# A change to a kernel

A Trainium2 kernel in raw Bass for eight cores. Each change is traced through the code before it is run; then its result is given, and at the end why.

## The inputs

From the reference program:

~~~python
kernel_name = 'mk_sandwich_d1_jaxref_1024_9a4362'
~~~

The reference program's inputs, by name, type and shape, before any split over the cores:

~~~text
L0_attn_x: float32 [8, 4096, 1024]
L0_attn_W_qkv: float32 [1024, 3072]
L0_attn_W_o: float32 [1024, 1024]
L0_ffn_w1: float32 [4096, 1024]
L0_ffn_b1: float32 [4096]
L0_ffn_w2: float32 [1024, 4096]
L0_ffn_b2: float32 [1024]
L0_ffn_gamma: float32 [1024]
L0_ffn_beta: float32 [1024]
~~~

## The kernel

This version passes the check below. Parts that the changes do not touch are left out, as marked.

~~~python
import numpy as np
import contextlib
import concourse.bass as bass
import concourse.mybir as mybir
from concourse.bass_utils import run_bass_kernel_spmd
F32 = mybir.dt.float32
BF16 = mybir.dt.bfloat16
FP8 = mybir.dt.float8e4
I32 = mybir.dt.int32
AF = mybir.ActivationFunctionType
ALU = mybir.AluOpType
AX = mybir.AxisListType
M32 = 12582912.0
EPS = 1e-5
D = 1024
HID = 4096
NWP = 32
def build(NT=4096):
    T = NT // 128
    assert T == 32
    nc = bass.Bass("TRN2", target_bir_lowering=False)
    x_h = nc.dram_tensor("x", [NT, D], F32, kind="ExternalInput").ap()
    wqkv_h = nc.dram_tensor("w_qkv", [D, 3 * D], F32, kind="ExternalInput").ap()
    wo_h = nc.dram_tensor("w_o", [D, D], F32, kind="ExternalInput").ap()
    w1_h = nc.dram_tensor("w1", [HID, D], F32, kind="ExternalInput").ap()
    b1_h = nc.dram_tensor("b1", [1, HID], F32, kind="ExternalInput").ap()
    w2_h = nc.dram_tensor("w2", [D, HID], F32, kind="ExternalInput").ap()
    b2_h = nc.dram_tensor("b2", [1, D], F32, kind="ExternalInput").ap()
    gamma_h = nc.dram_tensor("gamma", [1, D], F32, kind="ExternalInput").ap()
    beta_h = nc.dram_tensor("beta", [1, D], F32, kind="ExternalInput").ap()
    out_h = nc.dram_tensor("out", [NT, D], F32, kind="ExternalOutput").ap()
    x1_h = nc.dram_tensor("x1s", [NT, D], F32, kind="Internal").ap()
    es = contextlib.ExitStack()
    SB_BYTES = 212768
    arena = es.enter_context(nc.sbuf_tensor("arena", [128, SB_BYTES // 4], F32))
    base = (nc.sbuf_base - SB_BYTES + 31) // 32 * 32
    def at(name, off, shape, dt):
        return nc.alloc_sbuf_tensor_at(name, [128] + shape, dt, offset=base + off).ap()
    O_WQKV = 0
    O_WO = O_WQKV + 49152
    O_W1 = O_WO + 16384
    O_W2 = O_W1 + 32768
    O_X = O_W2 + 32768
    O_H1T = O_X + 16384
    O_H1F = O_H1T + 4096
    O_KT = O_H1F + 4096
    O_KF = O_KT + 4096
    O_QF = O_KF + 4096
    O_QT = O_QF + 4096
    O_V = O_QT + 2048
    O_Y = O_V + 2048
    O_SBD = O_Y + 2048
    O_SC = O_SBD + 2048
    O_KSQ = O_SC + 4096
    O_JUNK = O_KSQ + 4096
    O_PC = O_JUNK + 1024
    O_LT = O_PC + 16384
    O_WQT = O_LT + 4096
    O_MASK = O_WQT + 2048
    O_ONES = O_MASK + 256
    O_B1R = O_ONES + 512
    O_ST = O_B1R + 2048
    assert O_ST + 2048 <= SB_BYTES
    wqkv = at("wqkv", O_WQKV, [8, 3072], BF16)
    wo = at("wo", O_WO, [8, 1024], BF16)
    w1p = at("w1p", O_W1, [4, HID], BF16)
    w1q = w1p.bitcast(FP8).rearrange("p b (n e) -> p b n e", e=2)
    w2p = at("w2p", O_W2, [16, D], BF16)
    w2q = w2p.bitcast(FP8).rearrange("p b (n e) -> p b n e", e=2)
    kst = at("kst", O_W1, [8, 1024], F32)
    wost = at("wost", O_W2, [8, 1024], F32)
    xs = at("xs", O_X, [4, 1024], F32)
    h1t = at("h1t", O_H1T, [2, 1024], BF16)
    h1f = at("h1f", O_H1F, [2, 8, 128], BF16)
    kt = at("kt", O_KT, [2, 1024], BF16)
    kf = at("kf", O_KF, [2, 8, 128], BF16)
    qf = at("qf", O_QF, [2, 8, 128], BF16)
    qt = at("qt", O_QT, [1024], BF16)
    vt = at("vt", O_V, [1024], BF16)
    yf = at("yf", O_Y, [8, 128], BF16)
    sbd = at("sbd", O_SBD, [8, 128], BF16)
    scT = at("scT", O_SC, [2, 8, 128], BF16)
    ksq = at("ksq", O_KSQ, [1024], F32)
    junk = at("junk", O_JUNK, [512], BF16)
    pc = at("pc", O_PC, [4, 1024], F32)
    lt = at("lt", O_LT, [2, 1024], BF16)
    wqtp = at("wqtp", O_WQT, [2, 512], BF16)
    wqt = wqtp.bitcast(FP8).rearrange("p i (n e) -> p i n e", e=2)
    mask = at("mask", O_MASK, [128], BF16)
    ones = at("ones", O_ONES, [128], F32)
    b1r = at("b1r", O_B1R, [1024], BF16)
    st = at("st", O_ST, [512], F32)
    iid = at("iid", O_KSQ, [128], I32)
# ... lines 94 to 100 left out
    zb = at("zb", O_WQKV + 40960, [2, 1024], F32)
    gam = at("gam", O_PC, [1024], F32)
    bet = at("bet", O_PC + 4096, [1024], F32)
    b2b = at("b2b", O_PC + 8192, [1024], F32)
    h4 = at("h4", O_PC + 12288, [1024], F32)
    xq1t = [at("xq1t0", O_LT, [1152], BF16), at("xq1t1", O_KSQ, [1152], BF16)]
    xq1f = [at("xq1f0", O_H1T, [9, 128], BF16), at("xq1f1", O_H1F, [9, 128], BF16)]
    _sc = [0]
    def cols(n):
        a = _sc[0]
        _sc[0] += n
        assert _sc[0] <= 512
        return st[:, a:a + n]
    epsv, eps2v = cols(1), cols(1)
    bn1, mv1, sd1, r1, nb1 = cols(12), cols(4), cols(2), cols(2), cols(2)
# ... lines 116 to 120 left out
    acc1, acc2, tot = cols(NWP), cols(NWP), cols(2)
    wm, wms, th, nth = cols(2), cols(2), cols(2), cols(2)
# ... lines 123 to 125 left out
    def c1(ap, i):
        return ap[:, i:i + 1]
    PP = [es.enter_context(nc.psum_tensor(f"pp{i}", [128, 1024], F32)) for i in range(3)]
    PZ = es.enter_context(nc.psum_tensor("pz", [128, 1024], F32))
    PM = PZ[:, 0:512]
    PSS = PZ[:, 512:1024]
    def nK(t):
        return 0 if t == 0 else 3 + 7 * (t - 1)
    def nQ(t):
        return 1 if t == 0 else 3 + 7 * (t - 1) + 3
    def nV(t):
        return 2 if t == 0 else 3 + 7 * (t - 1) + 5
    def nSC(t, g):
        return 3 + 7 * t + 1 + g
    def nY(t):
        return 3 + 7 * t + 4
    def nWO(t):
        return 3 + 7 * t + 6
    def nF(t, s):
        if t == 0:
            return 3 + 7 * (T - 1) + (0, 3, 5, 7)[s]
        return 3 + 7 * T + 1 + 4 * (t - 1) + s
    def pair(n):
        return PP[n % 3]
    def half(n, h):
        return PP[n % 3][:, h * 512:(h + 1) * 512]
    def sem(name):
        return es.enter_context(nc.semaphore(name))
    s_fr = [sem(f"pair_emptied{i}") for i in range(3)]
    def emptied(n, h=1):
        return 2 * (n // 3) + 1 + h
    def before(n, h=1):
        return 2 * (n // 3) - 1 + h
# ... lines 159 to 163 left out
    s_qld, s_vld = sem("wq_loaded"), sem("wv_loaded")
    s_kc, s_osum, s_oc = sem("wk_centred"), sem("wo_summed"), sem("wo_centred")
# ... lines 166 to 170 left out
    s_sd2, s_bn3, s_sd3 = sem("ln2_sd"), sem("ln3_stats"), sem("ln3_sd")
    s_ksq, s_ksr, s_ksd = sem("k_squares"), sem("k_sums"), sem("k_sd")
    s_h1tp = [sem(f"h1_transposed{i}") for i in range(2)]
    s_ktp = [sem(f"k_transposed{i}") for i in range(2)]
    s_qtp = [sem(f"q_transposed{i}") for i in range(2)]
    s_K, s_Q, s_V = sem("pe_k"), sem("pe_q"), sem("pe_v")
    s_sc, s_Y, s_upd, s_wo = sem("pe_scores"), sem("pe_y"), sem("pe_state"), sem("pe_wo")
    s_S = sem("state_out")
    s_wld = [sem(f"piece_loaded{i}") for i in range(4)]
    s_abs, s_lt, s_q = sem("piece_summed"), sem("piece_lt"), sem("piece_quantized")
    s_wtp = [sem(f"piece_transposed{i}") for i in range(2)]
    s_tot, s_mm, s_th = sem("w_total"), sem("pe_w_mean"), sem("w_threshold")
    s_gbl = [sem(f"affine_loaded{i}") for i in range(3)]
    s_xq1 = sem("xq1")
    s_xq1tp = [sem(f"xq1_transposed{i}") for i in range(2)]
    s_f1, s_f2 = sem("pe_ffn1"), sem("pe_ffn2")
    s_xq2 = sem("xq2")
    s_xq2tp = [sem(f"xq2_transposed{i}") for i in range(4)]
    s_z, s_bn5, s_sd5, s_r5, s_zn, s_out = (sem("z_out"), sem("ln5_stats"), sem("ln5_sd"),
                                            sem("ln5_r"), sem("zn"), sem("out_ready"))
    plan = [[] for _ in range(T)]
    todo = ([("sum", 0, j) for j in range(NWP)], [("sum", 1, j) for j in range(NWP)],
            [("quant", 0, j) for j in range(NWP)] + [("quant", 1, j) for j in range(NWP)])
    for i in range(T):
        if i < 8:
            plan[i] = todo[0][4 * i:4 * i + 4]
        elif i < 16:
            plan[i] = todo[1][4 * (i - 8):4 * (i - 8) + 4] + todo[2][2 * (i - 9):2 * (i - 8)] * (i >= 9)
        else:
            plan[i] = todo[2][14 + 4 * (i - 16):18 + 4 * (i - 16)]
    pieces = [p for row in plan for p in row]
    assert len(pieces) == 4 * NWP
    place = {p: q for q, p in enumerate(pieces)}
    nsum = [sum(1 for p in pieces[:q] if p[0] == "sum") for q in range(len(pieces))]
    nqua = [sum(1 for p in pieces[:q] if p[0] == "quant") for q in range(len(pieces))]
    def piece_src(p):
        j = p[2]
        if p[1] == 0:
            return w1_h[j * 128:(j + 1) * 128, :]
        return (w2_h[(j // 4) * 128:(j // 4 + 1) * 128, :]
                .rearrange("p (e b n) -> p e b n", e=2, b=4)[:, :, j % 4, :])
    es.enter_context(nc.Block())
    def pe_program(PE):
        def proj(u, n, c0, sem_done):
            hf = h1f[:, u % 2]
            for h in range(2):
                if before(n, h) > 0:
                    PE.wait_ge(s_fr[n % 3], before(n, h))
                for kk in range(8):
                    if u == 0 and c0 == 1024 and h == 0:
                        PE.wait_ge(s_kc, kk + 1)
                    mi = PE.matmul(half(n, h), lhsT=hf[:, kk, :],
                                   rhs=wqkv[:, kk, c0 + h * 512:c0 + (h + 1) * 512],
                                   start=(kk == 0), stop=(kk == 7))
                mi.then_inc(sem_done, 1)
        def scores(t, g):
            n = nSC(t, g)
            PE.wait_ge(s_fr[n % 3], before(n))
            for h in range(8 * g, 8 * g + 8):
                par, j = h % 2, h // 2
                a = par * 512 + (j - 4 * g) * 128
                mi = PE.matmul(pair(n)[:, a:a + 128],
                               lhsT=kf[par * 64:par * 64 + 64, t % 2, j, :],
                               rhs=qf[par * 64:par * 64 + 64, t % 2, j, :],
                               start=True, stop=True, tile_position=(par * 64, 0),
                               skip_group_check=True)
            mi.then_inc(s_sc, 1)
        def attend(t):
            n = nY(t)
            PE.wait_ge(s_fr[n % 3], before(n))
            if t == 0:
                PE.wait_ge(s_S0, 1)
            else:
                PE.wait_ge(s_S, 2 * t)
            for j in range(8):
                PE.matmul(pair(n)[:, j * 128:(j + 1) * 128], lhsT=sbd[:, j, :],
                          rhs=qf[:, t % 2, j, :], start=(j % 4 == 0), stop=False,
                          skip_group_check=True)
            PE.wait_ge(s_fr[nV(t) % 3], emptied(nV(t)))
            for g in range(2):
                PE.wait_ge(s_fr[nSC(t, g) % 3], emptied(nSC(t, g)))
                for h in range(8 * g, 8 * g + 8):
                    par, j = h % 2, h // 2
                    mi = PE.matmul(pair(n)[par * 64:par * 64 + 64, j * 128:(j + 1) * 128],
                                   lhsT=vt[:, h * 64:(h + 1) * 64], rhs=scT[:, par, j, :],
                                   start=False, stop=True, tile_position=(0, par * 64),
                                   skip_group_check=True)
                mi.then_inc(s_Y, 1)
        def state(t):
            for h in range(16):
                par, j = h % 2, h // 2
                mi = PE.matmul(PSS[par * 64:par * 64 + 64, j * 64:(j + 1) * 64],
                               lhsT=kt[:, t % 2, h * 64:(h + 1) * 64],
                               rhs=vt[:, h * 64:(h + 1) * 64],
                               start=(t == 0 and h < 2), stop=True,
                               tile_position=(0, par * 64), skip_group_check=True)
            mi.then_inc(s_upd, 1)
        def out_proj(t):
            n = nWO(t)
            PE.wait_ge(s_fr[nY(t) % 3], emptied(nY(t)))
            for h in range(2):
                PE.wait_ge(s_fr[n % 3], before(n, h))
                for kk in range(8):
                    if t == 0 and h == 0:
                        PE.wait_ge(s_oc, kk + 1)
                    mi = PE.matmul(half(n, h), lhsT=yf[:, kk, :],
                                   rhs=wo[:, kk, h * 512:(h + 1) * 512],
                                   start=(kk == 0), stop=(kk == 7))
                mi.then_inc(s_wo, 1)
        def ffn1(t, slabs):
            xf = xq1f[t % 2]
            if 0 in slabs:
                PE.wait_ge(s_xq1tp[t % 2], 16 * (t // 2 + 1))
            for s in slabs:
                n = nF(t, s)
                PE.wait_ge(s_fr[n % 3], before(n))
                for h in range(2):
                    b = 2 * s + h
                    g = b % 4
                    PE.matmul(half(n, h), lhsT=xf[32 * g:32 * g + 4, 8, :],
                              rhs=b1r[32 * g:32 * g + 4, (b // 4) * 512:(b // 4) * 512 + 512],
                              start=True, stop=False, tile_position=(32 * g, 0),
                              skip_group_check=True)
            for s in slabs:
                n = nF(t, s)
                for h in range(2):
                    c0 = (2 * s + h) * 512
                    for kk in range(8):
                        mi = PE.matmul(half(n, h), lhsT=xf[:, kk, :],
                                       rhs=w1q[:, kk % 4, c0:c0 + 512, kk // 4],
                                       start=False, stop=(kk == 7), skip_group_check=True)
                mi.then_inc(s_f1, 1)
        def ffn2(t):
            for h in range(2):
                if t >= 1:
                    PE.wait_ge(s_z, 2 * (t - 1) + h + 1)
                for kk in range(32):
                    if h == 0 and kk % 8 == 0:
                        PE.wait_ge(s_xq2tp[kk // 8], 16 * (t + 1))
                    mi = PE.matmul(PZ[:, h * 512:(h + 1) * 512], lhsT=xq2f[:, t % 2, kk, :],
                                   rhs=w2q[:, kk % 16, h * 512:(h + 1) * 512, kk // 16],
                                   start=(kk == 0), stop=(kk == 31))
                mi.then_inc(s_f2, 1)
        PE.wait_ge(s_cst, 1)
        for i in range(-1, T):
            t, u = i, i + 1
            if u < T:
                PE.wait_ge(s_h1tp[u % 2], 16 * (u // 2 + 1))
                proj(u, nK(u), 1024, s_K)
            else:
                PE.wait_ge(s_wtp[0], 16 * NWP)
                PE.wait_ge(s_wtp[1], 16 * NWP)
                PE.wait_ge(s_b1r, 16 * 16)
                ffn1(0, [0])
            if t >= 0:
                PE.wait_ge(s_ktp[t % 2], 16 * (t // 2 + 1))
                PE.wait_ge(s_qtp[t % 2], 16 * (t // 2 + 1))
                scores(t, 0)
                scores(t, 1)
            if u < T:
                if u == 0:
                    PE.wait_ge(s_qld, 16)
                proj(u, nQ(u), 0, s_Q)
            else:
                ffn1(0, [1])
            if t >= 0:
                attend(t)
                if t < T - 1:
                    state(t)
            if u < T:
                if u == 0:
                    PE.wait_ge(s_vld, 16)
                proj(u, nV(u), 2048, s_V)
            else:
                ffn1(0, [2])
            if i in (8, 16):
                k = i // 8 - 1
                PE.wait_ge(s_tot, k + 1)
                PE.matmul(PM[:, k:k + 1], lhsT=ones[:], rhs=c1(tot, k), start=True,
                          stop=True, skip_group_check=True).then_inc(s_mm, 1)
            if t >= 0:
                out_proj(t)
        ffn1(0, [3])
        for t in range(T):
            if t + 1 < T:
                ffn1(t + 1, [0, 1])
                ffn1(t + 1, [2, 3])
            ffn2(t)
    def dve_program(V):
        def ln1(t):
            xb = xs[:, t % 4]
            V.wait_ge(s_xld[t % 4], 16 * (t // 4 + 1))
            V.bn_stats(out=bn1[:, 0:6], in_=xb[:, 0:512])
            V.bn_stats(out=bn1[:, 6:12], in_=xb[:, 512:1024])
            V.drain()
            V.bn_aggr(out=mv1[:, 2 * (t % 2):2 * (t % 2) + 2], in_=bn1[:]).then_inc(s_bn1, 1)
        def ln1_r(t):
            p = t % 2
            V.wait_ge(s_sd1, t + 1)
            V.reciprocal(out=c1(r1, p), in_=c1(sd1, p))
            V.drain()
            V.tensor_scalar(out=c1(nb1, p), in0=c1(mv1, 2 * p), scalar1=c1(r1, p),
                            scalar2=-1.0, op0=ALU.mult, op1=ALU.mult).then_inc(s_r1, 1)
        def x1(t):
            n = nWO(t)
            xb = xs[:, t % 4]
            V.wait_ge(s_sd2, t + 1)
            V.reciprocal(out=r2, in_=c1(sd2, t % 2))
            V.drain()
            for h in range(2):
                V.scalar_tensor_tensor(out=xb[:, h * 512:(h + 1) * 512], in0=half(n, h),
                                       scalar=r2, in1=xb[:, h * 512:(h + 1) * 512],
                                       op0=ALU.mult, op1=ALU.add).then_inc(s_fr[n % 3], 1)
        def ln3(t):
            xb = xs[:, t % 4]
            V.drain()
            V.bn_stats(out=bn3[:, 0:6], in_=xb[:, 0:512])
            V.bn_stats(out=bn3[:, 6:12], in_=xb[:, 512:1024])
            V.drain()
            V.bn_aggr(out=mv3[:, 2 * t:2 * t + 2], in_=bn3[:]).then_inc(s_bn3, 1)
        def masks(t):
            if t >= 1:
                V.wait_ge(s_Y, 2 * t)
            for g in range(2):
                n = nSC(t, g)
                V.wait_ge(s_sc, 2 * t + g + 1)
                V.tensor_tensor(
                    out=scT[:, :, 4 * g:4 * g + 4, :],
                    in0=pair(n).rearrange("p (a j n) -> p a j n", a=2, j=4),
                    in1=mask[:].unsqueeze(1).unsqueeze(1).broadcast_to([128, 2, 4, 128]),
                    op=ALU.mult).then_inc(s_fr[n % 3], 2)
        def k_sums(t):
            V.wait_ge(s_ksq, t + 1)
            V.tensor_reduce(out=khs, in_=ksq[:].rearrange("p (h e) -> p h e", e=64),
                            axis=AX.X, op=ALU.add).then_inc(s_ksr, 1)
        def v_scaled(t):
            n = nV(t)
            V.wait_ge(s_ksd, t + 1)
            V.reciprocal(out=rk, in_=ksd)
            V.drain()
            V.wait_ge(s_V, 2 * t + 2)
            V.tensor_tensor(out=vt[:].rearrange("p (h e) -> p h e", e=64),
                            in0=pair(n).rearrange("p (h e) -> p h e", e=64),
                            in1=rk.unsqueeze(-1).broadcast_to([128, 16, 64]),
                            op=ALU.mult).then_inc(s_fr[n % 3], 2)
        def quant_piece(p):
            q = place[p]
            j = nqua[q]
            V.wait_ge(s_lt, j + 1)
            if j >= 2:
                V.wait_ge(s_wtp[j % 2], 16 * (j // 2))
            V.scalar_tensor_tensor(out=wqt[:, j % 2].rearrange("p n e -> p e n"),
                                   in0=pc[:, q % 4].rearrange("p (e n) -> p e n", e=2),
                                   scalar=c1(th, p[1]),
                                   in1=lt[:, j % 2].rearrange("p (e n) -> p e n", e=2),
                                   op0=ALU.is_gt, op1=ALU.subtract,
                                   saturate=False).then_inc(s_q, 1)
        def w_total(k):
            V.wait_ge(s_abs, NWP * (k + 1))
            V.tensor_reduce(out=c1(tot, k), in_=(acc1, acc2)[k], axis=AX.X,
                            op=ALU.add).then_inc(s_tot, 1)
        def w_threshold(k):
            V.wait_ge(s_mm, k + 1)
            V.tensor_scalar(out=c1(wm, k), in0=PM[:, k:k + 1], scalar1=1.0 / (D * HID),
                            scalar2=EPS, op0=ALU.mult, op1=ALU.max)
            V.drain()
            V.tensor_scalar(out=c1(wms, k), in0=c1(wm, k), scalar1=1.0 / 127.0,
                            scalar2=None, op0=ALU.mult)
            V.tensor_scalar(out=c1(th, k), in0=c1(wm, k), scalar1=0.5, scalar2=None,
                            op0=ALU.mult)
            V.tensor_scalar(out=c1(nth, k), in0=c1(wm, k), scalar1=-0.5, scalar2=None,
                            op0=ALU.mult)
            V.drain().then_inc(s_th, 1)
        def front_a(t):
            V.wait_ge(s_xld[t % 4], 16 * ((T + t) // 4 + 1))
            if t == 0:
                V.wait_ge(s_gbl[0], 16)
                V.wait_ge(s_gbl[1], 16)
            if t < 2:
                V.memset(xq1t[t][:, 1024:1152], 0.0)
            V.scalar_tensor_tensor(out=h4[:], in0=xs[:, t % 4], scalar=c1(mv3, 2 * t),
                                   in1=gam[:], op0=ALU.subtract, op1=ALU.mult)
            V.drain()
            V.scalar_tensor_tensor(out=h4[:], in0=h4[:], scalar=c1(c3, t), in1=bet[:],
                                   op0=ALU.mult, op1=ALU.add)
# ... lines 456 to 482 left out
        def absmax(t, s):
            n = nF(t, s)
            V.wait_ge(s_fr[n % 3], emptied(n))
            V.tensor_reduce(out=c1(amq, s), in_=gsb[:, s * 1024:(s + 1) * 1024], axis=AX.X,
                            op=ALU.max, apply_absolute_value=True)
# ... lines 488 to 523 left out
        def ln5_r(t):
            p = t % 2
            V.wait_ge(s_sd5, t + 1)
            V.reciprocal(out=c1(r5, p), in_=c1(sd5, p))
            V.drain()
            V.tensor_scalar(out=c1(nb5, p), in0=c1(mv5, 2 * p), scalar1=c1(r5, p),
                            scalar2=-1.0, op0=ALU.mult, op1=ALU.mult).then_inc(s_r5, 1)
        def final(t):
            V.wait_ge(s_zn, t + 1)
            V.tensor_tensor(out=xs[:, t % 4], in0=zb[:, t % 2], in1=xs[:, t % 4],
                            op=ALU.add).then_inc(s_out, 1)
# ... lines 535 to 540 left out
        V.tensor_scalar(out=mask[:], in0=iid[:], scalar1=0, scalar2=None, op0=ALU.is_ge)
# ... lines 542 to 556 left out
        V.tensor_copy(out=b1hi[:], in_=b1w[:])
        V.drain()
        V.tensor_tensor(out=b1lo[:], in0=b1w[:], in1=b1hi[:], op=ALU.subtract)
        V.drain().then_inc(s_b1s, 1)
        for i in range(-1, T + 1):
# ... lines 562 to 564 left out
            if 0 <= t - 1 < T:
                x1(t - 1)
            if f < T:
                ln1_r(f)
            if 0 <= t - 1 < T:
                ln3(t - 1)
            if t == 8 or t == 16:
                w_total(t // 8 - 1)
            if t == 9 or t == 17:
                w_threshold(t // 8 - 1)
            if 0 <= t < T:
                if t == 0:
                    V.wait_ge(s_b1r, 16 * 16)
                    V.memset(sbd[:], 0.0).then_inc(s_S0, 1)
                masks(t)
            if u < T:
                k_sums(u)
            if 0 <= t - 1 < T:
                V.wait_ge(s_sd3, t)
                V.reciprocal(out=c1(c3, t - 1), in_=c1(sd3, (t - 1) % 2))
            now = [p for p in plan[t] if p[0] == "quant"] if 0 <= t < T else []
            for p in now[:2]:
                quant_piece(p)
            if u < T:
                v_scaled(u)
            for p in now[2:]:
                quant_piece(p)
            if T - 2 <= t < T:
                front_a(f - T)
# ... lines 594 to 617 left out
    def act_program(A):
        def ln1_sd(t):
            p = t % 2
            A.wait_ge(s_bn1, t + 1)
            A.activation(out=c1(sd1, p), in_=c1(mv1, 2 * p + 1), func=AF.Sqrt,
                         bias=epsv).then_inc(s_sd1, 1)
        def h1(t):
            A.wait_ge(s_r1, t + 1)
            if t >= 2:
                A.wait_ge(s_h1tp[t % 2], 16 * (t // 2))
            A.activation(out=h1t[:, t % 2], in_=xs[:, t % 4], func=AF.Identity,
                         scale=c1(r1, t % 2), bias=c1(nb1, t % 2)).then_inc(s_h1, 1)
        def ln2_sd(t):
            n = nWO(t)
            A.wait_ge(s_wo, 2 * t + 1)
            A.activation(out=junk[:], in_=half(n, 0), func=AF.Square, accum_out=c1(ssq, 0))
            A.drain()
            A.activation(out=b0, in_=c1(ssq, 0), func=AF.Identity, scale=1.0 / D, bias=epsv)
            A.wait_ge(s_wo, 2 * t + 2)
            A.activation(out=junk[:], in_=half(n, 1), func=AF.Square, accum_out=c1(ssq, 1))
            A.drain()
            A.activation(out=c1(sd2, t % 2), in_=c1(ssq, 1), func=AF.Sqrt, scale=1.0 / D,
                         bias=b0).then_inc(s_sd2, 1)
        def ln3_sd(t):
            A.wait_ge(s_bn3, t + 1)
            A.activation(out=c1(sd3, t % 2), in_=c1(mv3, 2 * t + 1), func=AF.Sqrt,
                         scale=1.0 + EPS, bias=eps2v).then_inc(s_sd3, 1)
        def k_out(t):
            n = nK(t)
            if t >= 2:
                A.wait_ge(s_upd, t - 1)
                A.wait_ge(s_ktp[t % 2], 16 * (t // 2))
            for h in range(2):
                A.wait_ge(s_K, 2 * t + h + 1)
                A.copy(out=kt[:, t % 2, h * 512:(h + 1) * 512],
                       in_=half(n, h)).then_inc(s_fr[n % 3], 1)
            A.drain()
            if t >= 1:
                A.wait_ge(s_ksr, t)
            A.activation(out=ksq[:], in_=kt[:, t % 2], func=AF.Square).then_inc(s_ksq, 1)
        def q_out(t):
            n = nQ(t)
            if t >= 1:
                A.wait_ge(s_qtp[(t - 1) % 2], 16 * ((t - 1) // 2 + 1))
            for h in range(2):
                A.wait_ge(s_Q, 2 * t + h + 1)
                A.copy(out=qt[:, h * 512:(h + 1) * 512],
                       in_=half(n, h)).then_inc(s_fr[n % 3], 1)
        def k_sd(t):
            A.wait_ge(s_ksr, t + 1)
            A.activation(out=ksd, in_=khs, func=AF.Sqrt, scale=1.0 / 64,
                         bias=epsv).then_inc(s_ksd, 1)
        def y_out(t):
            n = nY(t)
            for h in range(2):
                A.wait_ge(s_Y, 2 * t + h + 1)
                A.copy(out=yf[:, 4 * h:4 * h + 4, :],
                       in_=half(n, h).rearrange("p (j n) -> p j n", n=128)
                       ).then_inc(s_fr[n % 3], 1)
        def state_out(t):
            A.wait_ge(s_upd, t + 1)
            for par in range(2):
                pp = slice(par * 64, par * 64 + 64)
                A.copy(out=sbd[pp, :, par * 64:par * 64 + 64],
                       in_=PSS[pp, :].rearrange("p (j e) -> p j e", e=64)).then_inc(s_S, 1)
        def piece_sum(p):
            q = place[p]
            A.wait_ge(s_wld[q % 4], 16 * (q // 4 + 1))
            A.activation(out=pc[:, q % 4], in_=pc[:, q % 4], func=AF.Abs,
                         accum_out=c1((acc1, acc2)[p[1]], p[2])).then_inc(s_abs, 1)
        def gelu(t, s):
            n = nF(t, s)
            A.wait_ge(s_f1, 4 * t + s + 1)
            if t >= 1:
                A.wait_ge(s_xq2, 4 * (t - 1) + s + 1)
            A.activation(out=gsb[:, s * 1024:(s + 1) * 1024], in_=pair(n)[:], func=AF.Gelu,
                         scale=c1(dq1, t % 2)).then_inc(s_fr[n % 3], 2)
        def ln5_sd(t):
            p = t % 2
            A.wait_ge(s_bn5, t + 1)
            A.activation(out=c1(sd5, p), in_=c1(mv5, 2 * p + 1), func=AF.Sqrt,
                         bias=epsv).then_inc(s_sd5, 1)
        def zn(t):
            p = t % 2
            A.wait_ge(s_r5, t + 1)
            A.activation(out=zb[:, p], in_=zb[:, p], func=AF.Identity, scale=c1(r5, p),
                         bias=c1(nb5, p)).then_inc(s_zn, 1)
# ... lines 705 to 707 left out
        for i in range(-1, T):
            t, u, f = i, i + 1, i + 2
            if t >= 1:
                ln2_sd(t - 1)
            if f < T:
                ln1_sd(f)
            if u < T:
                k_out(u)
            if f < T:
                h1(f)
            if t >= 1:
                ln3_sd(t - 1)
            if u == T:
                gelu(0, 0)
            now = [p for p in plan[t] if p[0] == "sum"] if t >= 0 else []
            if t == 0:
                A.wait_ge(s_b1r, 16 * 16)
                for kk in range(8):
                    A.wait_ge(s_old[kk], 16)
                    A.activation(out=wojk[:], in_=wost[:, kk], func=AF.Identity,
                                 scale=-1.0 / D, accum_out=c1(nmo, kk)).then_inc(s_osum, 1)
                    A.drain()
            for p in now[:1]:
                piece_sum(p)
            if u < T:
                q_out(u)
                k_sd(u)
            else:
                gelu(0, 1)
            if t >= 0:
                y_out(t)
            if 0 <= t < T - 1:
                state_out(t)
            for p in now[1:]:
                piece_sum(p)
            if u == T:
                gelu(0, 2)
        ln2_sd(T - 1)
        ln3_sd(T - 1)
        gelu(0, 3)
        for t in range(T + 1):
            if t >= 1:
# ... lines 750 to 757 left out
    def sp_program(SP):
        def rows(ap, t):
            return ap[t * 128:(t + 1) * 128, :]
        for t in range(2):
            SP.dma_start(out=xs[:, t], in_=rows(x_h, t)).then_inc(s_xld[t], 16)
        for kk in range(8):
            SP.dma_start(out=kst[:, kk],
                         in_=wqkv_h[kk * 128:(kk + 1) * 128, 1024:2048]).then_inc(s_kld[kk], 16)
        SP.wait_ge(s_cst, 1)
        for g in range(4):
            SP.dma_start(out=b1w[32 * g:32 * g + 1].rearrange("p (c n) -> p c n", c=2),
                         in_=b1_h.rearrange("o (c g n) -> o c g n", c=2, g=4)[:, :, g, :]
                         ).then_inc(s_b1, 16)
        SP.wait_ge(s_h1, 1)
        SP.dma_start_transpose(out=h1f[:, 0], in_=h1t[:, 0]).then_inc(s_h1tp[0], 16)
        SP.dma_start(out=xs[:, 2], in_=rows(x_h, 2)).then_inc(s_xld[2], 16)
        SP.wait_ge(s_h1, 2)
        SP.dma_start_transpose(out=h1f[:, 1], in_=h1t[:, 1]).then_inc(s_h1tp[1], 16)
        SP.wait_ge(s_b1s, 1)
        for g in range(4):
            for r in range(4):
                SP.dma_start(out=b1r[32 * g + r:32 * g + r + 1],
                             in_=(b1hi, b1hi, b1lo, b1lo)[r][32 * g:32 * g + 1]
                             ).then_inc(s_b1r, 16)
        for i in range(-1, T):
            t, u, f = i, i + 1, i + 2
            if t >= 1:
                n = nWO(t - 1)
                SP.wait_ge(s_fr[n % 3], emptied(n))
                SP.dma_start(out=rows(x1_h, t - 1), in_=xs[:, (t - 1) % 4]
                             ).then_inc(s_xst[(t - 1) % 4], 16)
            if u < T:
                SP.wait_ge(s_fr[nK(u) % 3], emptied(nK(u)))
                if u >= 2:
                    SP.wait_ge(s_sc, 2 * (u - 1))
                SP.dma_start_transpose(out=kf[:, u % 2], in_=kt[:, u % 2]
                                       ).then_inc(s_ktp[u % 2], 16)
            if 2 <= f < T:
                SP.wait_ge(s_h1, f + 1)
                SP.wait_ge(s_V, 2 * (f - 1))
                SP.dma_start_transpose(out=h1f[:, f % 2], in_=h1t[:, f % 2]
                                       ).then_inc(s_h1tp[f % 2], 16)
            if t >= 0:
                x = t + 3
                if t >= 1:
                    SP.wait_ge(s_xst[x % 4], 16 * ((t - 1) // 4 + 1))
                    SP.wait_ge(s_bn3, t)
                SP.dma_start(out=xs[:, x % 4], in_=rows(x_h, x) if x < T else rows(x1_h, x - T)
                             ).then_inc(s_xld[x % 4], 16)
            if u < T:
                SP.wait_ge(s_fr[nQ(u) % 3], emptied(nQ(u)))
                if u >= 2:
                    SP.wait_ge(s_Y, 2 * (u - 1))
                SP.dma_start_transpose(out=qf[:, u % 2], in_=qt[:]).then_inc(s_qtp[u % 2], 16)
            for p in plan[t] if t >= 0 else []:
                if p[0] == "quant":
                    j = nqua[place[p]]
                    SP.wait_ge(s_q, j + 1)
                    if p[1] == 0:
                        SP.dma_start_transpose(out=w1p[:, :, p[2] * 128:(p[2] + 1) * 128],
                                               in_=wqtp[:, j % 2]).then_inc(s_wtp[j % 2], 16)
                    else:
                        c, b = p[2] // 4, p[2] % 4
                        SP.dma_start_transpose(out=w2p[:, 4 * b:4 * b + 4, c * 128:(c + 1) * 128],
                                               in_=wqtp[:, j % 2]).then_inc(s_wtp[j % 2], 16)
            if t >= T - 2:
                SP.wait_ge(s_xq1, t - (T - 2) + 1)
                SP.dma_start_transpose(out=xq1f[t % 2], in_=xq1t[t % 2]
                                       ).then_inc(s_xq1tp[t % 2], 16)
        n = nWO(T - 1)
        SP.wait_ge(s_fr[n % 3], emptied(n))
        SP.dma_start(out=rows(x1_h, T - 1), in_=xs[:, (T - 1) % 4]
                     ).then_inc(s_xst[(T - 1) % 4], 16)
        SP.wait_ge(s_xst[(T - 1) % 4], 16 * ((T - 1) // 4 + 1))
        SP.wait_ge(s_bn3, T)
        SP.dma_start(out=xs[:, 3], in_=rows(x1_h, 3)).then_inc(s_xld[3], 16)
        for s in range(4):
            SP.wait_ge(s_xq2, s + 1)
# ... lines 836 to 864 left out
    def pool_program(GP):
        GP.iota(out=iid[:], pattern=[[1, 128]], base=0, channel_multiplier=-1)
        GP.drain().then_inc(s_iota, 1)
        wsrc = wqkv_h.rearrange("(c p) n -> p c n", p=128)
        GP.dma_start(out=wqkv[:, :, 0:1024], in_=wsrc[:, :, 0:1024]).then_inc(s_qld, 16)
        GP.dma_start(out=wqkv[:, :, 2048:3072], in_=wsrc[:, :, 2048:3072]).then_inc(s_vld, 16)
        GP.wait_ge(s_qld, 16)
        for kk in range(8):
            GP.dma_start(out=wost[:, kk], in_=wo_h[kk * 128:(kk + 1) * 128, :]
                         ).then_inc(s_old[kk], 16)
        for kk in range(8):
            GP.wait_ge(s_osum, kk + 1)
            GP.tensor_scalar(out=wo[:, kk], in0=wost[:, kk], scalar1=c1(nmo, kk),
                             scalar2=None, op0=ALU.add).then_inc(s_oc, 1)
        def below(p):
            q = place[p]
            j = nqua[q]
            GP.wait_ge(s_th, p[1] + 1)
            GP.wait_ge(s_wld[q % 4], 16 * (q // 4 + 1))
            if j >= 2:
                GP.wait_ge(s_q, j - 1)
            GP.tensor_scalar(out=lt[:, j % 2], in0=pc[:, q % 4], scalar1=c1(nth, p[1]),
                             scalar2=None, op0=ALU.is_lt).then_inc(s_lt, 1)
        for q, p in enumerate(pieces):
            if q >= 4:
                o = pieces[q - 4]
                if o[0] == "sum":
                    GP.wait_ge(s_abs, nsum[q - 4] + 1)
                else:
                    GP.wait_ge(s_q, nqua[q - 4] + 1)
            dst = pc[:, q % 4]
            if p[1] == 1:
                dst = dst.rearrange("p (e n) -> p e n", e=2)
            GP.dma_start(out=dst, in_=piece_src(p)).then_inc(s_wld[q % 4], 16)
            if q >= 2 and pieces[q - 2][0] == "quant":
                below(pieces[q - 2])
        below(pieces[-2])
        below(pieces[-1])
        GP.wait_ge(s_q, 2 * NWP)
        for k, (dst, src) in enumerate(((gam, gamma_h), (bet, beta_h), (b2b, b2_h))):
            GP.dma_start(out=dst[:], in_=src.partition_broadcast(128)).then_inc(s_gbl[k], 16)
    pe_program(nc.tensor)
    dve_program(nc.vector)
    act_program(nc.scalar)
    sp_program(nc.sync)
    pool_program(nc.gpsimd)
    es.close()
    return nc
def kernel(L0_attn_x, L0_attn_W_qkv, L0_attn_W_o, L0_ffn_w1, L0_ffn_b1,
           L0_ffn_w2, L0_ffn_b2, L0_ffn_gamma, L0_ffn_beta):
# ... lines 915 to 931 left out
~~~

## The check

Each version is built for the chip and then run in the instruction-level simulator with its race detector on. The run must end, and the outputs must be finite and agree with the reference within bounds. A version can fail by a data race, a semaphore race, a deadlock, NaN or inf, wrong values, a read of memory that it has not written, or a refusal by the build. The simulator fills memory that was never written with NaN and refuses most reads of bytes that still belong to an earlier tile.

## Change 1, to the kernel above

~~~diff
--- before.py
+++ after.py
@@ -42,7 +42,7 @@
     O_W2 = O_W1 + 32768
     O_X = O_W2 + 32768
     O_H1T = O_X + 16384
-    O_H1F = O_H1T + 4096
+    O_H1F = O_H1T + 2048
     O_KT = O_H1F + 4096
     O_KF = O_KT + 4096
     O_QF = O_KF + 4096
@@ -56,7 +56,7 @@
     O_PC = O_JUNK + 1024
     O_LT = O_PC + 16384
     O_WQT = O_LT + 4096
-    O_MASK = O_WQT + 2048
+    O_MASK = O_WQT + 4096
     O_ONES = O_MASK + 256
     O_B1R = O_ONES + 512
     O_ST = O_B1R + 2048
@@ -70,7 +70,7 @@
     kst = at("kst", O_W1, [8, 1024], F32)
     wost = at("wost", O_W2, [8, 1024], F32)
     xs = at("xs", O_X, [4, 1024], F32)
-    h1t = at("h1t", O_H1T, [2, 1024], BF16)
+    h1t = at("h1t", O_H1T, [1024], BF16)
     h1f = at("h1f", O_H1F, [2, 8, 128], BF16)
     kt = at("kt", O_KT, [2, 1024], BF16)
     kf = at("kf", O_KF, [2, 8, 128], BF16)
@@ -83,8 +83,9 @@
     ksq = at("ksq", O_KSQ, [1024], F32)
     junk = at("junk", O_JUNK, [512], BF16)
     pc = at("pc", O_PC, [4, 1024], F32)
+    pc2 = at("pc2", O_W2, [8, 1024], F32)
     lt = at("lt", O_LT, [2, 1024], BF16)
-    wqtp = at("wqtp", O_WQT, [2, 512], BF16)
+    wqtp = at("wqtp", O_WQT, [4, 512], BF16)
     wqt = wqtp.bitcast(FP8).rearrange("p i (n e) -> p i n e", e=2)
     mask = at("mask", O_MASK, [128], BF16)
     ones = at("ones", O_ONES, [128], F32)
@@ -104,7 +105,7 @@
     b2b = at("b2b", O_PC + 8192, [1024], F32)
     h4 = at("h4", O_PC + 12288, [1024], F32)
     xq1t = [at("xq1t0", O_LT, [1152], BF16), at("xq1t1", O_KSQ, [1152], BF16)]
-    xq1f = [at("xq1f0", O_H1T, [9, 128], BF16), at("xq1f1", O_H1F, [9, 128], BF16)]
+    xq1f = [at("xq1f0", O_WQT, [9, 128], BF16), at("xq1f1", O_H1F, [9, 128], BF16)]
     _sc = [0]
     def cols(n):
         a = _sc[0]
@@ -132,18 +133,18 @@
     def nK(t):
         return 0 if t == 0 else 3 + 7 * (t - 1)
     def nQ(t):
-        return 1 if t == 0 else 3 + 7 * (t - 1) + 3
+        return 1 if t == 0 else 3 + 7 * (t - 1) + 1
     def nV(t):
-        return 2 if t == 0 else 3 + 7 * (t - 1) + 5
+        return 2 if t == 0 else 3 + 7 * (t - 1) + 4
     def nSC(t, g):
-        return 3 + 7 * t + 1 + g
+        return 3 + 7 * t + 2 + g
     def nY(t):
-        return 3 + 7 * t + 4
+        return 3 + 7 * t + 5
     def nWO(t):
         return 3 + 7 * t + 6
     def nF(t, s):
         if t == 0:
-            return 3 + 7 * (T - 1) + (0, 3, 5, 7)[s]
+            return 3 + 7 * (T - 1) + (0, 1, 4, 7)[s]
         return 3 + 7 * T + 1 + 4 * (t - 1) + s
     def pair(n):
         return PP[n % 3]
@@ -176,9 +177,9 @@
     s_K, s_Q, s_V = sem("pe_k"), sem("pe_q"), sem("pe_v")
     s_sc, s_Y, s_upd, s_wo = sem("pe_scores"), sem("pe_y"), sem("pe_state"), sem("pe_wo")
     s_S = sem("state_out")
-    s_wld = [sem(f"piece_loaded{i}") for i in range(4)]
+    s_wld = [sem(f"piece_loaded{i}") for i in range(12)]
     s_abs, s_lt, s_q = sem("piece_summed"), sem("piece_lt"), sem("piece_quantized")
-    s_wtp = [sem(f"piece_transposed{i}") for i in range(2)]
+    s_wtp = [sem(f"piece_transposed{i}") for i in range(4)]
     s_tot, s_mm, s_th = sem("w_total"), sem("pe_w_mean"), sem("w_threshold")
     s_gbl = [sem(f"affine_loaded{i}") for i in range(3)]
     s_xq1 = sem("xq1")
@@ -188,21 +189,34 @@
     s_xq2tp = [sem(f"xq2_transposed{i}") for i in range(4)]
     s_z, s_bn5, s_sd5, s_r5, s_zn, s_out = (sem("z_out"), sem("ln5_stats"), sem("ln5_sd"),
                                             sem("ln5_r"), sem("zn"), sem("out_ready"))
+    gap = 12
+    line = [("sum", 0, j) for j in range(NWP)] + [("sum", 1, j) for j in range(gap)]
+    for j in range(NWP - gap):
+        line += [("sum", 1, gap + j), ("quant", 0, j)]
+    line += [("quant", 0, j) for j in range(NWP - gap, NWP)]
+    line += [("quant", 1, j) for j in range(NWP)]
+    cost = {"sum": 1.0, "quant": 1.75}
+    share = sum(cost[p[0]] for p in line) / (T - 2)
     plan = [[] for _ in range(T)]
-    todo = ([("sum", 0, j) for j in range(NWP)], [("sum", 1, j) for j in range(NWP)],
-            [("quant", 0, j) for j in range(NWP)] + [("quant", 1, j) for j in range(NWP)])
-    for i in range(T):
-        if i < 8:
-            plan[i] = todo[0][4 * i:4 * i + 4]
-        elif i < 16:
-            plan[i] = todo[1][4 * (i - 8):4 * (i - 8) + 4] + todo[2][2 * (i - 9):2 * (i - 8)] * (i >= 9)
-        else:
-            plan[i] = todo[2][14 + 4 * (i - 16):18 + 4 * (i - 16)]
+    spent = 0.0
+    for p in line:
+        plan[min(int(spent / share), T - 3)].append(p)
+        spent += cost[p[0]]
+    last_sum = [max(i for i in range(T) if ("sum", k, NWP - 1) in plan[i]) for k in range(2)]
+    assert all(p[0] == "sum" or last_sum[p[1]] + 2 <= i for i in range(T) for p in plan[i])
     pieces = [p for row in plan for p in row]
     assert len(pieces) == 4 * NWP
     place = {p: q for q, p in enumerate(pieces)}
     nsum = [sum(1 for p in pieces[:q] if p[0] == "sum") for q in range(len(pieces))]
     nqua = [sum(1 for p in pieces[:q] if p[0] == "quant") for q in range(len(pieces))]
+    early = 3 * NWP
+    def piece_buf(q):
+        b = q % 12 if q < early else q % 4
+        return (pc[:, b] if b < 4 else pc2[:, b - 4]), s_wld[b]
+    def piece_landed(q):
+        return 16 * (q // 12 + 1 if q < early else early // 12 + (q - early) // 4 + 1)
+    def buf_before(q):
+        return q - 12 if q < early else q - 12 if q < early + 4 else q - 4
     def piece_src(p):
         j = p[2]
         if p[1] == 0:
@@ -211,9 +225,9 @@
                 .rearrange("p (e b n) -> p e b n", e=2, b=4)[:, :, j % 4, :])
     es.enter_context(nc.Block())
     def pe_program(PE):
-        def proj(u, n, c0, sem_done):
+        def proj(u, n, c0, sem_done, halves=(0, 1)):
             hf = h1f[:, u % 2]
-            for h in range(2):
+            for h in halves:
                 if before(n, h) > 0:
                     PE.wait_ge(s_fr[n % 3], before(n, h))
                 for kk in range(8):
@@ -318,15 +332,10 @@
                 PE.wait_ge(s_h1tp[u % 2], 16 * (u // 2 + 1))
                 proj(u, nK(u), 1024, s_K)
             else:
-                PE.wait_ge(s_wtp[0], 16 * NWP)
-                PE.wait_ge(s_wtp[1], 16 * NWP)
+                for k in range(4):
+                    PE.wait_ge(s_wtp[k], 16 * 2 * NWP // 4)
                 PE.wait_ge(s_b1r, 16 * 16)
                 ffn1(0, [0])
-            if t >= 0:
-                PE.wait_ge(s_ktp[t % 2], 16 * (t // 2 + 1))
-                PE.wait_ge(s_qtp[t % 2], 16 * (t // 2 + 1))
-                scores(t, 0)
-                scores(t, 1)
             if u < T:
                 if u == 0:
                     PE.wait_ge(s_qld, 16)
@@ -334,20 +343,27 @@
             else:
                 ffn1(0, [1])
             if t >= 0:
+                PE.wait_ge(s_ktp[t % 2], 16 * (t // 2 + 1))
+                PE.wait_ge(s_qtp[t % 2], 16 * (t // 2 + 1))
+                scores(t, 0)
+                scores(t, 1)
+            if u < T:
+                if u == 0:
+                    PE.wait_ge(s_vld, 16)
+                proj(u, nV(u), 2048, s_V, (0,))
+            else:
+                ffn1(0, [2])
+            if t >= 0:
                 attend(t)
                 if t < T - 1:
                     state(t)
             if u < T:
-                if u == 0:
-                    PE.wait_ge(s_vld, 16)
-                proj(u, nV(u), 2048, s_V)
-            else:
-                ffn1(0, [2])
-            if i in (8, 16):
-                k = i // 8 - 1
-                PE.wait_ge(s_tot, k + 1)
-                PE.matmul(PM[:, k:k + 1], lhsT=ones[:], rhs=c1(tot, k), start=True,
-                          stop=True, skip_group_check=True).then_inc(s_mm, 1)
+                proj(u, nV(u), 2048, s_V, (1,))
+            for k in range(2):
+                if t == last_sum[k] + 1:
+                    PE.wait_ge(s_tot, k + 1)
+                    PE.matmul(PM[:, k:k + 1], lhsT=ones[:], rhs=c1(tot, k), start=True,
+                              stop=True, skip_group_check=True).then_inc(s_mm, 1)
             if t >= 0:
                 out_proj(t)
         ffn1(0, [3])
@@ -417,10 +433,10 @@
             q = place[p]
             j = nqua[q]
             V.wait_ge(s_lt, j + 1)
-            if j >= 2:
-                V.wait_ge(s_wtp[j % 2], 16 * (j // 2))
-            V.scalar_tensor_tensor(out=wqt[:, j % 2].rearrange("p n e -> p e n"),
-                                   in0=pc[:, q % 4].rearrange("p (e n) -> p e n", e=2),
+            if j >= 4:
+                V.wait_ge(s_wtp[j % 4], 16 * (j // 4))
+            V.scalar_tensor_tensor(out=wqt[:, j % 4].rearrange("p n e -> p e n"),
+                                   in0=piece_buf(q)[0].rearrange("p (e n) -> p e n", e=2),
                                    scalar=c1(th, p[1]),
                                    in1=lt[:, j % 2].rearrange("p (e n) -> p e n", e=2),
                                    op0=ALU.is_gt, op1=ALU.subtract,
@@ -568,10 +584,14 @@
                 ln1_r(f)
             if 0 <= t - 1 < T:
                 ln3(t - 1)
-            if t == 8 or t == 16:
-                w_total(t // 8 - 1)
-            if t == 9 or t == 17:
-                w_threshold(t // 8 - 1)
+            for k in range(2):
+                if t == last_sum[k] + 1:
+                    w_total(k)
+                if t == last_sum[k] + 2:
+                    w_threshold(k)
+            now = [p for p in plan[t] if p[0] == "quant"] if 0 <= t < T else []
+            for p in now[:1]:
+                quant_piece(p)
             if 0 <= t < T:
                 if t == 0:
                     V.wait_ge(s_b1r, 16 * 16)
@@ -582,8 +602,7 @@
             if 0 <= t - 1 < T:
                 V.wait_ge(s_sd3, t)
                 V.reciprocal(out=c1(c3, t - 1), in_=c1(sd3, (t - 1) % 2))
-            now = [p for p in plan[t] if p[0] == "quant"] if 0 <= t < T else []
-            for p in now[:2]:
+            for p in now[1:2]:
                 quant_piece(p)
             if u < T:
                 v_scaled(u)
@@ -623,9 +642,9 @@
                          bias=epsv).then_inc(s_sd1, 1)
         def h1(t):
             A.wait_ge(s_r1, t + 1)
-            if t >= 2:
-                A.wait_ge(s_h1tp[t % 2], 16 * (t // 2))
-            A.activation(out=h1t[:, t % 2], in_=xs[:, t % 4], func=AF.Identity,
+            if t >= 1:
+                A.wait_ge(s_h1tp[(t - 1) % 2], 16 * ((t - 1) // 2 + 1))
+            A.activation(out=h1t[:], in_=xs[:, t % 4], func=AF.Identity,
                          scale=c1(r1, t % 2), bias=c1(nb1, t % 2)).then_inc(s_h1, 1)
         def ln2_sd(t):
             n = nWO(t)
@@ -651,7 +670,9 @@
                 A.wait_ge(s_K, 2 * t + h + 1)
                 A.copy(out=kt[:, t % 2, h * 512:(h + 1) * 512],
                        in_=half(n, h)).then_inc(s_fr[n % 3], 1)
-            A.drain()
+        def k_square(t):
+            n = nK(t)
+            A.wait_ge(s_fr[n % 3], emptied(n))
             if t >= 1:
                 A.wait_ge(s_ksr, t)
             A.activation(out=ksq[:], in_=kt[:, t % 2], func=AF.Square).then_inc(s_ksq, 1)
@@ -682,8 +703,9 @@
                        in_=PSS[pp, :].rearrange("p (j e) -> p j e", e=64)).then_inc(s_S, 1)
         def piece_sum(p):
             q = place[p]
-            A.wait_ge(s_wld[q % 4], 16 * (q // 4 + 1))
-            A.activation(out=pc[:, q % 4], in_=pc[:, q % 4], func=AF.Abs,
+            buf, s_ld = piece_buf(q)
+            A.wait_ge(s_ld, piece_landed(q))
+            A.activation(out=buf, in_=buf, func=AF.Abs,
                          accum_out=c1((acc1, acc2)[p[1]], p[2])).then_inc(s_abs, 1)
         def gelu(t, s):
             n = nF(t, s)
@@ -713,13 +735,14 @@
                 ln1_sd(f)
             if u < T:
                 k_out(u)
+            else:
+                gelu(0, 0)
             if f < T:
                 h1(f)
+            if u < T:
+                k_square(u)
             if t >= 1:
                 ln3_sd(t - 1)
-            if u == T:
-                gelu(0, 0)
-            now = [p for p in plan[t] if p[0] == "sum"] if t >= 0 else []
             if t == 0:
                 A.wait_ge(s_b1r, 16 * 16)
                 for kk in range(8):
@@ -727,15 +750,17 @@
                     A.activation(out=wojk[:], in_=wost[:, kk], func=AF.Identity,
                                  scale=-1.0 / D, accum_out=c1(nmo, kk)).then_inc(s_osum, 1)
                     A.drain()
+            if u < T:
+                q_out(u)
+            else:
+                gelu(0, 1)
+            now = [p for p in plan[t] if p[0] == "sum"] if t >= 0 else []
             for p in now[:1]:
                 piece_sum(p)
-            if u < T:
-                q_out(u)
-                k_sd(u)
-            else:
-                gelu(0, 1)
             if t >= 0:
                 y_out(t)
+            if u < T:
+                k_sd(u)
             if 0 <= t < T - 1:
                 state_out(t)
             for p in now[1:]:
@@ -769,10 +794,10 @@
                          in_=b1_h.rearrange("o (c g n) -> o c g n", c=2, g=4)[:, :, g, :]
                          ).then_inc(s_b1, 16)
         SP.wait_ge(s_h1, 1)
-        SP.dma_start_transpose(out=h1f[:, 0], in_=h1t[:, 0]).then_inc(s_h1tp[0], 16)
+        SP.dma_start_transpose(out=h1f[:, 0], in_=h1t[:]).then_inc(s_h1tp[0], 16)
         SP.dma_start(out=xs[:, 2], in_=rows(x_h, 2)).then_inc(s_xld[2], 16)
         SP.wait_ge(s_h1, 2)
-        SP.dma_start_transpose(out=h1f[:, 1], in_=h1t[:, 1]).then_inc(s_h1tp[1], 16)
+        SP.dma_start_transpose(out=h1f[:, 1], in_=h1t[:]).then_inc(s_h1tp[1], 16)
         SP.wait_ge(s_b1s, 1)
         for g in range(4):
             for r in range(4):
@@ -795,7 +820,7 @@
             if 2 <= f < T:
                 SP.wait_ge(s_h1, f + 1)
                 SP.wait_ge(s_V, 2 * (f - 1))
-                SP.dma_start_transpose(out=h1f[:, f % 2], in_=h1t[:, f % 2]
+                SP.dma_start_transpose(out=h1f[:, f % 2], in_=h1t[:]
                                        ).then_inc(s_h1tp[f % 2], 16)
             if t >= 0:
                 x = t + 3
@@ -815,11 +840,11 @@
                     SP.wait_ge(s_q, j + 1)
                     if p[1] == 0:
                         SP.dma_start_transpose(out=w1p[:, :, p[2] * 128:(p[2] + 1) * 128],
-                                               in_=wqtp[:, j % 2]).then_inc(s_wtp[j % 2], 16)
+                                               in_=wqtp[:, j % 4]).then_inc(s_wtp[j % 4], 16)
                     else:
                         c, b = p[2] // 4, p[2] % 4
                         SP.dma_start_transpose(out=w2p[:, 4 * b:4 * b + 4, c * 128:(c + 1) * 128],
-                                               in_=wqtp[:, j % 2]).then_inc(s_wtp[j % 2], 16)
+                                               in_=wqtp[:, j % 4]).then_inc(s_wtp[j % 4], 16)
             if t >= T - 2:
                 SP.wait_ge(s_xq1, t - (T - 2) + 1)
                 SP.dma_start_transpose(out=xq1f[t % 2], in_=xq1t[t % 2]
@@ -880,26 +905,28 @@
             q = place[p]
             j = nqua[q]
             GP.wait_ge(s_th, p[1] + 1)
-            GP.wait_ge(s_wld[q % 4], 16 * (q // 4 + 1))
+            buf, s_ld = piece_buf(q)
+            GP.wait_ge(s_ld, piece_landed(q))
             if j >= 2:
                 GP.wait_ge(s_q, j - 1)
-            GP.tensor_scalar(out=lt[:, j % 2], in0=pc[:, q % 4], scalar1=c1(nth, p[1]),
+            GP.tensor_scalar(out=lt[:, j % 2], in0=buf, scalar1=c1(nth, p[1]),
                              scalar2=None, op0=ALU.is_lt).then_inc(s_lt, 1)
+        GP.wait_ge(s_oc, 8)
         for q, p in enumerate(pieces):
-            if q >= 4:
-                o = pieces[q - 4]
-                if o[0] == "sum":
-                    GP.wait_ge(s_abs, nsum[q - 4] + 1)
+            if q >= 3 and pieces[q - 3][0] == "quant":
+                below(pieces[q - 3])
+            if q >= 12:
+                o = buf_before(q)
+                if pieces[o][0] == "sum":
+                    GP.wait_ge(s_abs, nsum[o] + 1)
                 else:
-                    GP.wait_ge(s_q, nqua[q - 4] + 1)
-            dst = pc[:, q % 4]
+                    GP.wait_ge(s_q, nqua[o] + 1)
+            dst, s_ld = piece_buf(q)
             if p[1] == 1:
                 dst = dst.rearrange("p (e n) -> p e n", e=2)
-            GP.dma_start(out=dst, in_=piece_src(p)).then_inc(s_wld[q % 4], 16)
-            if q >= 2 and pieces[q - 2][0] == "quant":
-                below(pieces[q - 2])
-        below(pieces[-2])
-        below(pieces[-1])
+            GP.dma_start(out=dst, in_=piece_src(p)).then_inc(s_ld, 16)
+        for p in pieces[-3:]:
+            below(p)
         GP.wait_ge(s_q, 2 * NWP)
         for k, (dst, src) in enumerate(((gam, gamma_h), (bet, beta_h), (b2b, b2_h))):
             GP.dma_start(out=dst[:], in_=src.partition_broadcast(128)).then_inc(s_gbl[k], 16)
~~~

### Trace

1. The diff, hunk by hunk.
- Layout: `O_H1F` is 2048 bytes lower, `wqtp` grows to four 1024-byte slots, and `O_MASK` sits 4096 after `O_WQT`. Net growth is 0.
- `h1t` becomes one slot. `pc2` takes eight 4096-byte slots at `O_W2`. `xq1f[0]` moves from `O_H1T` to `O_WQT`.
- `nQ`, `nV`, `nSC`, `nY` and `nF` are renumbered.
- `s_wld` has 12 entries and `s_wtp` has 4. The plan is rebuilt, with `piece_buf`, `piece_landed` and `buf_before`.
- PE: Q goes before the scores and the halves of V straddle `attend`/`state`. The mean matmul moves.
- DVE: totals and thresholds follow `last_sum`, and one quant runs before `masks`.
- ACT: `k_square` is split off, and `q_out`, `k_sd` and the gelus move.
- SP and Pool: new slots, a wait on `s_oc` at 8, and `below` three pieces late.

2. PSUM numbering. From 3+7t: K(u) +0, Q(u) +1, scores +2 and +3, V(u) +4, Y +5, WO +6. Does every pair wait for the pair three earlier? V half 0 waits for Q's first half, and half 1 for both. Y waits for scores 0, WO for scores 1, and the next K for V. The next Q waits for Y, and the next scores 0 for WO. Each consumer gives two increments, so `emptied`/`before` still count correctly. `nF(0)` at +0, +1, +4, +7 fits. Closed by `PE.wait_ge(s_fr[n % 3], before(n, h))`.

3. `vt` is read by `attend(t)` and `state(t)` while V(u) is half issued. May `v_scaled(u)` overwrite it early? It waits `s_V` at 2u+2, which needs half 1, issued after `state(t)`. The Trainium skill states that matmuls complete in program order, so the old `vt` has been read.

4. `h1t` with one slot: h1(1) waits `s_h1tp[0]` at 16, h1(2) `s_h1tp[1]` at 16, h1(31) `s_h1tp[0]` at 256. Each is the full count for the preceding tile. SP issues tile f-1 one iteration earlier and needs only PE work already issued, so no cycle forms.

5. `k_square` reads `kt` without the drain. Its wait `emptied(n)` is met by the copies' own completion increments. `ksq` is still guarded by `s_ksr`. Closed.

6. The plan. Cost is 64 + 112 = 176, and share is 176/30 = 5.867. Sum 0's last piece starts at 31, row 5. The first quant 0 starts at 45, row 7, equal to 5+2. Sum 1's last starts at 96.25, row 16. The first quant 1 starts at 120, row 20. The last quant starts at 174.25, row 29. Both assertions hold. The total, matmul and threshold fall at 6, 6, 7 and 17, 17, 18.

7. Piece buffers. For q=0..11 no wait is needed after `s_oc`, since `wost` was then read by ACT and by Pool. q=12 waits for piece 0. q=96 uses slot 0, whose last early user is 84 = 96-12, and its ninth load gives 144 = 16*(8+0+1). q=100 waits for 96 and expects 160. There are 64 sums plus 32 quant 0 before q=96, so `pc2` is never loaded for a W2 quant. The first `w2p` transpose waits `s_q` at 33, after DVE has consumed every `pc2` quant; the sums ended before `s_th`. Closed.

8. Can Pool, DVE and ACT lock? `below(45)` comes at q=48, with DMAs to 47 issued, and waits `s_th` at 1 from DVE row 7. ACT rows up to 7 need no piece above 47. In the tail, `below(q)` follows DMA q+2, which waits for quant q-2, already earlier on DVE. The `lt` slot waits for quant j-2. A quant needs transpose j-4, and a row holds at most four quants, so that one was issued in an earlier SP row. No cycle appears.

9. `s_wtp`: 64 quants over four slots give 16 each, and PE waits 16*64//4 = 256. Exact.

10. `xq1f[0]` at `O_WQT` is 9*128*2 = 2304 bytes: `wqtp` slots 0 and 1 and 256 bytes of slot 2. Who still reads them? Quants j=60, 61, 62 use slots 0, 1, 2, and their SP transposes are issued in rows up to 29. At t=30 SP waits `s_xq1` at 1 and issues `dma_start_transpose(out=xq1f[t % 2], ...)` into those bytes. Does anything before that observe completion of transposes 60 to 62?
- DVE's last `s_wtp` waits are for 56 to 59.
- PE waits for 256 only at i=31, after SP's write.
- Pool waits `s_q` at 64, which says the quants were written, not that the DMAs read them. `front_a(0)` waits `s_gbl`, which leads to the same place.
- `v_scaled(31)` leads back to `s_h1tp` for tile 31, issued in row 29 ahead of transposes 61 and 62. `s_ktp` and `s_qtp` for tile 31 are waited for at i=31.

11. Does the shared SP queue supply the order? The Trainium skill's DMA page says that nothing orders DMAs across the 16 engines, and that the completion semaphore is the ordering available. Within one queue of one engine, a later completion implies that earlier reads ended, but the bytes of the two transfers need not be on the same engine. The old home `O_H1T` was covered: its last reader was observed by PE, then by `s_V`, then by DVE. The new home has no such chain through PE and `s_V` for transposes 61 and 62. The printed code also waits on `s_xst` between an SP store and an SP reload of the same `xs` slot.

12. `front_b` is partly left out, so a wait there is not visible. An unchanged wait written for two `s_wtp` semaphores at 512 could not be met now, so none with that count can be there. `xq1f[1]` stays over `h1f`, whose readers PE finished before `s_V` at 64.

13. `ffn1(0,[0])`, gelu(0,0), scores(31), gelu(0,1), `ffn1(0,[2])`, attend(31): each wait is met by an earlier item in the other engine's order. No hang.

14. Weighing. Numbering, buffers, counts and plan all close. One access looks open: the DMA write of `xq1f[0]` at SP t=30 against the DMA reads of `wqtp` by transposes 60 to 62, with no `s_wtp` wait for those transposes between them. In time they lie well apart, so values would probably be right. A detector that works from semaphores should report a data race, while one that treats a single DMA queue as ordered would let it pass. The forecast is a data race, with real doubt on that last point.

Verdict before the run: it fails with a data race (chance of passing: 42 in 100).

### Result

The version passed the check. It also gave the right result on a Trainium2 chip.

## Why change 1 passed

A near version failed with a data race:

~~~text
RaceCondition: Single-core race (core 0)
READ(kt_52) without proper synchronization with prior op WRITE(kt_52) which is Activation instruction #4, but this READ is only synchronized with Activation instructions through #3.
Prior Instruction I-12845 : ACT TensorCopy out=[dt.bfloat16@kt_52_set:[[2048, 128], [1, 512]]] in=[dt.float32@pp0_set:[[1024, 128], [1, 512]]]  update:S[pair_emptied0]++1
Current Instruction I-12851 : ACT Activation out=[dt.float32@ksq_60_set:[[1024, 128], [1, 1024]]] in=[dt.bfloat16@kt_52_set:[[2048, 128], [1, 1024]], 0, 1, 0] func=ActivationFunctionType.Square  update:S[k_squares]++1
~~~

From that version to this one (the hunks that bear on the fault; 6 others are left out):

~~~diff
--- before.py
+++ after.py
@@ -663,4 +672,6 @@
                        in_=half(n, h)).then_inc(s_fr[n % 3], 1)
         def k_square(t):
+            n = nK(t)
+            A.wait_ge(s_fr[n % 3], emptied(n))
             if t >= 1:
                 A.wait_ge(s_ksr, t)
@@ -728,6 +740,4 @@
             if f < T:
                 h1(f)
-            else:
-                A.drain()
             if u < T:
                 k_square(u)
~~~

The easiest place to break is the Square on ACT. The parent had `A.drain()` between the two copies into `kt` and `A.activation(out=ksq[:], in_=kt[:, t % 2], func=AF.Square)`. The change removes that drain and puts `h1(f)` in between.

The rule comes from the message: a read by ACT of bytes that ACT wrote must be synchronized with the write's completion. Program order is not enough.

The near version's `k_square` had only `s_ksr`, for `t >= 1`, and drained only in the `else` of `if f < T`. Its run names a copy from `pp0` that increments `pair_emptied0`, and a Square that increments `k_squares` and is synchronized only through #3, while the copy is #4. Tile 0 is likely: #4 is very early in ACT's stream, and `pp0` is the pair of K(0). The `s_ksr` wait of later tiles would not cover their copies either, since it reports only the sums of tile t-1.

This version adds `A.wait_ge(s_fr[n % 3], emptied(n))`. `emptied(n)` is `2 * (n // 3) + 2`, and no consumer of the pair's next user can increment before that count, so the last two increments are exactly the two copies. K(1), the next user after K(0), may write its first half at a count of 1, but its own copies come later in ACT's order. For K(0) the wait is 2.

The other large risk also closes: `pc2` shares `O_W2` with `wost` and `w2p`. `GP.wait_ge(s_oc, 8)` precedes the first load. `early` is 96, equal to 64 sums plus 32 W1 quants, so no W2 quant piece uses `pc2` (W2 sum pieces do). The first `w2p` transpose waits for `s_q` at 33.

The trace in hindsight. Step 5 closed the place where the near version broke. Step 14 turned the open point of steps 10 and 11 into a data race. The count there is right: 2304 bytes cover `wqtp` slots 0, 1 and 256 bytes of slot 2, and no `s_wtp` wait observes transposes 60 to 62 before SP issues the `xq1f[0]` transpose; but SP first waits on `s_xst[1]` at 128, for a store that it issued after them on the same queue.

What was assumed is that no wait covers this pair. The hazard is a write after a read. The DMA page says that within one queue of one engine a later completion implies that earlier reads have finished. Step 11 cited this, and step 14 still ranked the race first. Nothing is ordered across engines, so this does not prove safety by itself; but the store that SP waits for runs on all 16 engines, so its full count covers these transposes' reads whatever their split. The simulator pass does not settle that, and the chip run shows a right result only.

The piece counts, plan rows, `s_wtp` total of 256 and `s_wld` values 144 and 160 recount correctly.

To carry over. When a drain between two ACT instructions is replaced by a wait, check that the reader waits for a count that cannot be reached before the writes complete; here the writes themselves increment the semaphore. For a DMA that overwrites what an earlier DMA on the same queue reads, look also for a wait between them on a DMA that was issued after the reader on that queue and runs on all 16 engines, before you call the wait missing.
